# Re-peeled expert-block loops on the Vector and Tensor engines, with the staged-build option removed

A Trainium2 kernel in raw Bass, reviewed for correctness before it was run.

## The reference

~~~python
import numpy as np
import jax
import jax.numpy as jnp
def _softmax(x, axis=-1):
    return jax.nn.softmax(x, axis=axis)
def _gelu(x):
    return jax.nn.gelu(x, approximate=True)
def _silu(x):
    return jax.nn.silu(x)
def _sigmoid(x):
    return jax.nn.sigmoid(x)
def _layernorm(x, axis=-1, eps=1e-05):
    m = jnp.mean(x, axis=axis, keepdims=True)
    v = jnp.var(x, axis=axis, keepdims=True)
    return (x - m) / jnp.sqrt(v + eps)
def _scatter_add(tgt, idx, src, axis=0):
    return tgt.at[idx].add(src)
def _segment_sum(src, seg, n):
    return jax.ops.segment_sum(src, seg, n)
kernel_name = 'mk_macaron_d1_jaxref_r8_aa4001'
def setup_inputs(seed: int=0):
    np.random.seed(seed)
    _w = jnp.asarray
    def _L0_attn_setup():
        import jax, jax.numpy as jnp
        import numpy as np
        B, T, D = (8, 256, 128)
        FF = 4 * D
        EPS = 1e-05
        def layer_norm(x, g, b):
            mu = jnp.mean(x, axis=-1, keepdims=True)
            var = jnp.var(x, axis=-1, keepdims=True)
            return (x - mu) * jax.lax.rsqrt(var + EPS) * g + b
        def token_shift(x):
            return jnp.pad(x, ((0, 0), (1, 0), (0, 0)))[:, :-1]
        def wkv_scan(k, v, time_decay, time_first):
            w = -jnp.exp(time_decay)
            u = time_first
            def step(carry, kv):
                aa, bb, pp = carry
                kt, vt = kv
                ww = u + kt
                p = jnp.maximum(pp, ww)
                e1 = jnp.exp(pp - p)
                e2 = jnp.exp(ww - p)
                out = (e1 * aa + e2 * vt) / (e1 * bb + e2)
                ww2 = pp + w
                p2 = jnp.maximum(ww2, kt)
                e1b = jnp.exp(ww2 - p2)
                e2b = jnp.exp(kt - p2)
                return ((e1b * aa + e2b * vt, e1b * bb + e2b, p2), out)
            z = jnp.zeros((k.shape[0], k.shape[2]), k.dtype)
            init = (z, z, jnp.full_like(z, -1e+38))
            _, outs = jax.lax.scan(step, init, (jnp.moveaxis(k, 1, 0), jnp.moveaxis(v, 1, 0)))
            return jnp.moveaxis(outs, 0, 1)
        key = jax.random.key(seed)
        ks = jax.random.split(key, 20)
        rn = lambda k, s, sc=0.02: jax.random.normal(k, s, jnp.float32) * sc
        return {'x': jax.random.normal(ks[0], (B, T, D), jnp.float32), 'ln1_g': jnp.ones((D,), jnp.float32), 'ln1_b': jnp.zeros((D,), jnp.float32), 'ln2_g': jnp.ones((D,), jnp.float32), 'ln2_b': jnp.zeros((D,), jnp.float32), 'tm_mix_k': jax.random.uniform(ks[1], (D,), jnp.float32), 'tm_mix_v': jax.random.uniform(ks[2], (D,), jnp.float32), 'tm_mix_r': jax.random.uniform(ks[3], (D,), jnp.float32), 'time_decay': rn(ks[4], (D,), 1.0), 'time_first': rn(ks[5], (D,), 0.5), 'wk': rn(ks[6], (D, D)), 'wv': rn(ks[7], (D, D)), 'wr': rn(ks[8], (D, D)), 'wo': rn(ks[9], (D, D)), 'cm_mix_k': jax.random.uniform(ks[10], (D,), jnp.float32), 'cm_mix_r': jax.random.uniform(ks[11], (D,), jnp.float32), 'cwk': rn(ks[12], (D, FF)), 'cwv': rn(ks[13], (FF, D)), 'cwr': rn(ks[14], (D, D))}
    _L0_attn_in = _L0_attn_setup()
    def _L0_ffn_setup():
        import jax, jax.numpy as jnp
        import numpy as np
        E = 16
        H = 128
        F = 256
        TOP_K = 1
        B, S = (2, 128)
        key = jax.random.key(seed)
        ks = jax.random.split(key, 7)
        s = 0.02
        return {'hidden_states': jax.random.normal(ks[0], (B, S, H), jnp.float32), 'w_router': jax.random.normal(ks[1], (E, H), jnp.float32) * s, 'gate_up_proj': jax.random.normal(ks[2], (E, H, 2 * F), jnp.float32) * s, 'down_proj': jax.random.normal(ks[3], (E, F, H), jnp.float32) * s, 'w_gate': jax.random.normal(ks[4], (F, H), jnp.float32) * s, 'w_up': jax.random.normal(ks[5], (F, H), jnp.float32) * s, 'w_down': jax.random.normal(ks[6], (H, F), jnp.float32) * s}
    _L0_ffn_in = _L0_ffn_setup()
    _d = {'L0_attn_x': _L0_attn_in['x'], 'L0_attn_ln1_g': _L0_attn_in['ln1_g'], 'L0_attn_ln1_b': _L0_attn_in['ln1_b'], 'L0_attn_ln2_g': _L0_attn_in['ln2_g'], 'L0_attn_ln2_b': _L0_attn_in['ln2_b'], 'L0_attn_tm_mix_k': _L0_attn_in['tm_mix_k'], 'L0_attn_tm_mix_v': _L0_attn_in['tm_mix_v'], 'L0_attn_tm_mix_r': _L0_attn_in['tm_mix_r'], 'L0_attn_time_decay': _L0_attn_in['time_decay'], 'L0_attn_time_first': _L0_attn_in['time_first'], 'L0_attn_wk': _L0_attn_in['wk'], 'L0_attn_wv': _L0_attn_in['wv'], 'L0_attn_wr': _L0_attn_in['wr'], 'L0_attn_wo': _L0_attn_in['wo'], 'L0_attn_cm_mix_k': _L0_attn_in['cm_mix_k'], 'L0_attn_cm_mix_r': _L0_attn_in['cm_mix_r'], 'L0_attn_cwk': _L0_attn_in['cwk'], 'L0_attn_cwv': _L0_attn_in['cwv'], 'L0_attn_cwr': _L0_attn_in['cwr'], 'L0_ffn_w_router': _L0_ffn_in['w_router'], 'L0_ffn_gate_up_proj': _L0_ffn_in['gate_up_proj'], 'L0_ffn_down_proj': _L0_ffn_in['down_proj'], 'L0_ffn_w_gate': _L0_ffn_in['w_gate'], 'L0_ffn_w_up': _L0_ffn_in['w_up'], 'L0_ffn_w_down': _L0_ffn_in['w_down']}
    _x0 = _d['L0_attn_x']
    _d['L0_attn_x'] = jax.random.normal(jax.random.fold_in(jax.random.key(seed), 1), (4, 512, 128), dtype=_x0.dtype)
    del _x0
    return _d
def reference(L0_attn_x, L0_attn_ln1_g, L0_attn_ln1_b, L0_attn_ln2_g, L0_attn_ln2_b, L0_attn_tm_mix_k, L0_attn_tm_mix_v, L0_attn_tm_mix_r, L0_attn_time_decay, L0_attn_time_first, L0_attn_wk, L0_attn_wv, L0_attn_wr, L0_attn_wo, L0_attn_cm_mix_k, L0_attn_cm_mix_r, L0_attn_cwk, L0_attn_cwv, L0_attn_cwr, L0_ffn_w_router, L0_ffn_gate_up_proj, L0_ffn_down_proj, L0_ffn_w_gate, L0_ffn_w_up, L0_ffn_w_down):
    def _L0_attn_ref(x, ln1_g, ln1_b, ln2_g, ln2_b, tm_mix_k, tm_mix_v, tm_mix_r, time_decay, time_first, wk, wv, wr, wo, cm_mix_k, cm_mix_r, cwk, cwv, cwr):
        import jax, jax.numpy as jnp
        import numpy as np
        B, T, D = (8, 256, 128)
        FF = 4 * D
        EPS = 1e-05
        def layer_norm(x, g, b):
            mu = jnp.mean(x, axis=-1, keepdims=True)
            var = jnp.var(x, axis=-1, keepdims=True)
            return (x - mu) * jax.lax.rsqrt(var + EPS) * g + b
        def token_shift(x):
            return jnp.pad(x, ((0, 0), (1, 0), (0, 0)))[:, :-1]
        def wkv_scan(k, v, time_decay, time_first):
            w = -jnp.exp(time_decay)
            u = time_first
            def step(carry, kv):
                aa, bb, pp = carry
                kt, vt = kv
                ww = u + kt
                p = jnp.maximum(pp, ww)
                e1 = jnp.exp(pp - p)
                e2 = jnp.exp(ww - p)
                out = (e1 * aa + e2 * vt) / (e1 * bb + e2)
                ww2 = pp + w
                p2 = jnp.maximum(ww2, kt)
                e1b = jnp.exp(ww2 - p2)
                e2b = jnp.exp(kt - p2)
                return ((e1b * aa + e2b * vt, e1b * bb + e2b, p2), out)
            z = jnp.zeros((k.shape[0], k.shape[2]), k.dtype)
            init = (z, z, jnp.full_like(z, -1e+38))
            _, outs = jax.lax.scan(step, init, (jnp.moveaxis(k, 1, 0), jnp.moveaxis(v, 1, 0)))
            return jnp.moveaxis(outs, 0, 1)
        h = layer_norm(x, ln1_g, ln1_b)
        hx = token_shift(h)
        k = jnp.einsum('btd,de->bte', h * tm_mix_k + hx * (1.0 - tm_mix_k), wk)
        v = jnp.einsum('btd,de->bte', h * tm_mix_v + hx * (1.0 - tm_mix_v), wv)
        r = jax.nn.sigmoid(jnp.einsum('btd,de->bte', h * tm_mix_r + hx * (1.0 - tm_mix_r), wr))
        wkv = wkv_scan(k, v, time_decay, time_first)
        x = x + jnp.einsum('btd,de->bte', r * wkv, wo)
        h = layer_norm(x, ln2_g, ln2_b)
        hx = token_shift(h)
        kk = jnp.einsum('btd,df->btf', h * cm_mix_k + hx * (1.0 - cm_mix_k), cwk)
        kk = jnp.square(jax.nn.relu(kk))
        rr = jax.nn.sigmoid(jnp.einsum('btd,de->bte', h * cm_mix_r + hx * (1.0 - cm_mix_r), cwr))
        x = x + rr * jnp.einsum('btf,fd->btd', kk, cwv)
        return x
    def _L0_ffn_ref(hidden_states, w_router, gate_up_proj, down_proj, w_gate, w_up, w_down):
        import jax, jax.numpy as jnp
        import numpy as np
        E = 16
        H = 128
        F = 256
        TOP_K = 1
        B, S = (2, 128)
        b, s, h = hidden_states.shape
        x = hidden_states.reshape(-1, h)
        logits = x @ w_router.T
        _, top_idx = jax.lax.top_k(logits, TOP_K)
        mask = jax.nn.one_hot(top_idx, E, dtype=logits.dtype).sum(axis=1)
        scores = jax.nn.sigmoid(logits) * mask
        masked_inputs = scores.T[:, :, None] * x[None, :, :]
        gate_up = jnp.einsum('eth,ehf->etf', masked_inputs, gate_up_proj)
        gate, up = jnp.split(gate_up, 2, axis=-1)
        expert_out = jnp.einsum('etf,efh->eth', up * jax.nn.silu(gate), down_proj)
        shared = jax.nn.silu(x @ w_gate.T) * (x @ w_up.T) @ w_down.T
        out = shared + expert_out.sum(axis=0)
        return out.reshape(b, s, h)
    x = L0_attn_x
    x = x + 0.5 * _L0_ffn_ref(_layernorm(x, axis=-1), L0_ffn_w_router, L0_ffn_gate_up_proj, L0_ffn_down_proj, L0_ffn_w_gate, L0_ffn_w_up, L0_ffn_w_down)
    x = x + _L0_attn_ref(_layernorm(x, axis=-1), L0_attn_ln1_g, L0_attn_ln1_b, L0_attn_ln2_g, L0_attn_ln2_b, L0_attn_tm_mix_k, L0_attn_tm_mix_v, L0_attn_tm_mix_r, L0_attn_time_decay, L0_attn_time_first, L0_attn_wk, L0_attn_wv, L0_attn_wr, L0_attn_wo, L0_attn_cm_mix_k, L0_attn_cm_mix_r, L0_attn_cwk, L0_attn_cwv, L0_attn_cwr)
    x = x + 0.5 * _L0_ffn_ref(_layernorm(x, axis=-1), L0_ffn_w_router, L0_ffn_gate_up_proj, L0_ffn_down_proj, L0_ffn_w_gate, L0_ffn_w_up, L0_ffn_w_down)
    return x
_drawn_inputs = setup_inputs
def setup_inputs(seed=0):
    import zlib
    import numpy as np
    out = dict(_drawn_inputs(seed))
    spreads = {'L0_attn_ln1_g': (1.0, 0.6),
     'L0_attn_ln1_b': (0.0, 0.8),
     'L0_attn_ln2_g': (1.0, 0.6),
     'L0_attn_ln2_b': (0.0, 0.8)}
    factors = {'L0_attn_tm_mix_k': 8.0,
     'L0_attn_tm_mix_v': 8.0,
     'L0_attn_tm_mix_r': 8.0,
     'L0_attn_time_decay': 8.0,
     'L0_attn_time_first': 8.0,
     'L0_attn_wk': 8.0,
     'L0_attn_wv': 7.765,
     'L0_attn_wr': 8.0,
     'L0_attn_wo': 7.893,
     'L0_attn_cm_mix_k': 8.0,
     'L0_attn_cm_mix_r': 8.0,
     'L0_attn_cwk': 8.0,
     'L0_attn_cwv': 8.0,
     'L0_attn_cwr': 8.0,
     'L0_ffn_w_router': 8.0,
     'L0_ffn_gate_up_proj': 8.0,
     'L0_ffn_down_proj': 8.0,
     'L0_ffn_w_gate': 8.0,
     'L0_ffn_w_up': 8.0,
     'L0_ffn_w_down': 8.0}
    for name, (base, spread) in spreads.items():
        noise = np.random.default_rng([zlib.crc32(name.encode()), seed]).standard_normal(out[name].shape)
        drawn = base * np.exp(spread * noise) if base else spread * noise
        out[name] = jnp.asarray(drawn.astype(out[name].dtype))
    for name, factor in factors.items():
        out[name] = (out[name] * factor).astype(out[name].dtype)
    return out
~~~

## The kernel before

This version passed the check below.

Parts that the change does not touch are left out, as marked.

~~~python
from contextlib import ExitStack
import concourse.bass as bass
from concourse import mybir
ALU = mybir.AluOpType
ACT = mybir.ActivationFunctionType
AX = mybir.AxisListType
F32 = mybir.dt.float32
BF16 = mybir.dt.bfloat16
I32 = mybir.dt.int32
P = 128
EPS = 1e-5
ROUND = float(2 ** 23)
LOWEST = -1e38
def macaron_kernel(nc, t_in, out, upto=4):
    x_in = t_in["L0_attn_x"]
    NB, T, D = x_in.shape
    assert D == P and T % P == 0
    J = T // P
    NT = NB * J
    E, _, F2 = t_in["L0_ffn_gate_up_proj"].shape
    FM = F2 // 2
    FC = FM // P
    FS = t_in["L0_ffn_w_gate"].shape[0]
    SC = FS // P
    CF = t_in["L0_attn_cwk"].shape[1]
    CC = CF // P
    NBLK = NT + E - 1
    WMIX = ("k", "v", "r")
    KD = 2
    ctx = ExitStack()
    with ctx:
        def sb(name, shape, dt=F32):
            return ctx.enter_context(nc.sbuf_tensor(name, shape, dt))
        def sem(name):
            return ctx.enter_context(nc.semaphore(name))
        bank = [ctx.enter_context(nc.psum_tensor(f"bank{i}", [P, 512], F32)) for i in range(8)]
        slots_dram = nc.dram_tensor("slots_dram", [NBLK * P, D], F32, kind="Internal").ap()
        moe_dram = nc.dram_tensor("moe_dram", [NBLK * P, D], F32, kind="Internal").ap()
        gate_up = sb("gate_up", [P, E, F2])
        down = sb("down", [P, E, FC, D])
        w_gate_raw = sb("w_gate_raw", [P, SC, D])
        w_up_raw = sb("w_up_raw", [P, SC, D])
# ... lines 43 to 55 left out
        VEC = ["ln1_g", "ln1_b", "ln2_g", "ln2_b", "tm_mix_k", "tm_mix_v", "tm_mix_r",
               "time_decay", "time_first", "cm_mix_k", "cm_mix_r"]
        vec = {v: sb(v, [P, 1]) for v in VEC}
        one_minus = sb("one_minus", [P, 3])
        decay_exp = sb("decay_exp", [P, 1])
        decay = sb("decay", [P, 1])
        decay_row = sb("decay_row", [P, T])
# ... lines 63 to 71 left out
        X = sb("X", [P, NT, D])
# ... lines 73 to 95 left out
        slot_f = sb("slot_f", [P, NT])
        slot = sb("slot", [P, NT], I32)
        past = sb("past", [1, NBLK, E - 1])
        block_expert_f = sb("block_expert_f", [1, NBLK])
# ... lines 100 to 102 left out
        NXB = 4
# ... lines 104 to 107 left out
        maT = [sb(f"maT{i}", [P, FC, P]) for i in range(2)]
        yb = [sb(f"yb{i}", [P, D]) for i in range(NXB)]
        def tiles(ap, b):
            return ap[:, J * b:J * b + J, :]
        def flat(ap, b):
            return ap[:, J * b:J * b + J, :].rearrange("p t d -> p (t d)")
        def two(name, shape):
            return [sb(f"{name}{i}", shape) for i in range(2)]
        a_stats = two("a_stats", [P, J, 6])
        a_mv = two("a_mv", [P, J, 2])
# ... lines 118 to 151 left out
        s_wmoe = sem("s_wmoe")
        s_watt = sem("s_watt")
        s_zero_set = sem("s_zero_set")
        s_zeroed = sem("s_zeroed")
# ... lines 156 to 181 left out
        s_sres = sem("s_sres")
        s_xb = [sem(f"s_xb{i}") for i in range(NXB)]
        s_xbTp = sem("s_xbTp")
        s_xbT = sem("s_xbT")
        s_mgu = sem("s_mgu")
        s_mg = sem("s_mg")
        s_ma = sem("s_ma")
        s_maTp = sem("s_maTp")
        s_maT = sem("s_maT")
        s_my = sem("s_my")
        s_yb = sem("s_yb")
        s_yst = [sem(f"s_yst{i}") for i in range(NXB)]
        s_yg = [sem(f"s_yg{b}") for b in range(NB)]
        s_x1 = sem("s_x1")
        s_out = sem("s_out")
        ATT = ["a_stats", "a_mv", "a_veps", "a_rstd", "a_norm", "h1Tp", "h1T", "k", "v", "r", "th_r", "peak",
               "d_now", "d_out", "d_old", "d_neg", "d_pos", "e2b", "e1b", "e2", "e1", "kv", "aa", "bb",
               "num_new", "num_old", "den_old", "den", "num", "rden", "wkv", "rw", "wo", "x2", "c_stats",
               "c_mv", "c_veps", "c_rstd", "h2", "h2Tp", "h2T", "dh", "mix_k", "mix_r", "cwk", "pos_kk",
               "kk_d", "kk_g", "rr", "th_rr", "cwv", "x12", "rcv", "x_att"]
        sa = {n: sem("s_" + n + "_a") for n in ATT}
        s_edge = sem("s_edge")
        s_omix = sem("s_omix")
        s_wmix = sem("s_wmix")
        s_dexp = sem("s_dexp")
        s_prep = sem("s_prep")
        x_dram = x_in.rearrange("b (t p) d -> b p t d", p=P)
        out_dram = out.rearrange("b (t p) d -> b p t d", p=P)
        def after(v, n):
            return v * n
        block = ctx.enter_context(nc.Block())
        @block.sync
        def _(sp):
            for b in range(NB):
                sp.dma_start(tiles(X, b), x_dram[b]).then_inc(s_x[b], 16)
                if b == 0:
                    sp.dma_start(w_router_raw[:, :], t_in["L0_ffn_w_router"]).then_inc(s_wsh, 16)
                    sp.dma_start(w_gate_raw[:, :, :], t_in["L0_ffn_w_gate"].rearrange(
                        "(c p) d -> p c d", p=P)).then_inc(s_wsh, 16)
                    sp.dma_start(w_up_raw[:, :, :], t_in["L0_ffn_w_up"].rearrange(
                        "(c p) d -> p c d", p=P)).then_inc(s_wsh, 16)
                    sp.dma_start(w_down_raw[:, :], t_in["L0_ffn_w_down"]).then_inc(s_wsh, 16)
            sp.wait_ge(s_zero_set, 1)
            q = 0
            while q < NBLK * P:
                n = min(8 * P, NBLK * P - q)
                sp.dma_start(slots_dram[q:q + n, :].rearrange("(p r) d -> p (r d)", p=P),
                             zero_rows[:, :n // P * D]).then_inc(s_zeroed, 16)
                q += n
            for e in range(0, E, 4):
                sp.dma_start(gate_up[:, e:e + 4, :], t_in["L0_ffn_gate_up_proj"][e:e + 4].rearrange(
                    "e h f -> h e f")).then_inc(s_wmoe, 16)
                sp.dma_start(down[:, e:e + 4, :, :], t_in["L0_ffn_down_proj"][e:e + 4].rearrange(
                    "e (c p) d -> p e c d", p=P)).then_inc(s_wmoe, 16)
            for v in VEC:
                sp.dma_start(vec[v][:, :], t_in["L0_attn_" + v].rearrange("(p a) -> p a", a=1)
                             ).then_inc(s_watt, 16)
            for m in WMIX:
                sp.dma_start(w_tm[m][:, :], t_in["L0_attn_w" + m]).then_inc(s_watt, 16)
            sp.dma_start(wo[:, :], t_in["L0_attn_wo"]).then_inc(s_watt, 16)
            sp.dma_start(cwk[:, :], t_in["L0_attn_cwk"]).then_inc(s_watt, 16)
            sp.dma_start(cwr[:, :], t_in["L0_attn_cwr"]).then_inc(s_watt, 16)
            sp.dma_start(cwv[:, :, :], t_in["L0_attn_cwv"].rearrange("(c p) d -> p c d", p=P)
                         ).then_inc(s_watt, 16)
            def load_block(n, i):
                sp.dma_start(xb[n % NXB][:, :], slots_dram[bass.ts(i, P), :]).then_inc(s_xb[n % NXB], 16)
            def run_blocks(v):
                sp.wait_ge(s_scat, 16 * NT * (v + 1))
                o = v * NBLK
                for i in range(NXB):
                    if v:
                        sp.wait_ge(s_xbTp, o + i - NXB + 1)
                    load_block(o + i, i)
                loops = (NBLK - NXB) // NXB
                with sp.Fori(0, loops) as r:
                    for k in range(NXB):
                        sp.wait_ge(s_xbTp, r * NXB + (o + k + 1))
                        load_block(o + k, r * NXB + (NXB + k))
                for i in range(NXB * (loops + 1), NBLK):
                    sp.wait_ge(s_xbTp, o + i - NXB + 1)
                    load_block(o + i, i)
            run_blocks(0)
            if upto > 2:
                run_blocks(1)
            for b in range(NB):
                if upto == 2:
                    sp.wait_ge(sa["x_att"], b + 1)
                else:
                    sp.wait_ge(s_x1, b + 1 if upto <= 1 else NB + b + 1)
                sp.dma_start(out_dram[b], tiles(X, b)).then_inc(s_out, 16)
            sp.wait_ge(s_out, 16 * NB)
        @block.gpsimd
        def _(g):
            g.memset(zero_rows[:, :], 0.0).then_inc(s_zero_set, 1)
            g.memset(ident[:, :], 0.0).then_inc(s_cmem, 1)
            g.memset(before[:, :], 1.0).then_inc(s_cmem, 1)
            g.memset(carry[:, :, :], 1.0).then_inc(s_cmem, 1)
            g.memset(ones[:, :], 1.0).then_inc(s_const, 1)
            g.memset(half_neg[:, :], -0.5).then_inc(s_const, 1)
            g.memset(ones_row[:, :], 1.0).then_inc(s_const, 1)
            g.memset(block_end[:, :], 0.0).then_inc(s_const, 1)
            g.iota(rank[:, :], pattern=[[-1, E]], base=E, channel_multiplier=0,
                   allow_small_or_imprecise_dtypes=True).then_inc(s_const, 1)
            g.iota(block_no[:, :], pattern=[[1, NBLK]], base=0, channel_multiplier=0,
                   allow_small_or_imprecise_dtypes=True).then_inc(s_const, 1)
            g.wait_ge(s_cmem, 3)
            g.affine_select(out=ident[:, :], in_=ident[:, :], compare_op=ALU.not_equal, fill=1.0,
                            base=0, pattern=[[-1, P]], channel_multiplier=1).then_inc(s_const, 1)
            g.affine_select(out=before[:, :], in_=before[:, :], compare_op=ALU.is_gt, fill=0.0,
                            base=0, pattern=[[1, P]], channel_multiplier=-1).then_inc(s_const, 1)
            g.affine_select(out=carry[:, :, :], in_=carry[:, :, :], compare_op=ALU.is_gt, fill=0.0,
                            base=0, pattern=[[0, E], [1, NT]], channel_multiplier=0
                            ).then_inc(s_const, 1)
            def rsqrt_ffn(v):
                for b in range(NB):
                    n = v * NB + b + 1
                    g.wait_ge(s_mv, n)
# ... lines 299 to 301 left out
                    g.tensor_tensor(rstd[:, J * b:J * b + J], veps[:, J * b:J * b + J],
                                    half_neg[:, 0:J], ALU.pow).then_inc(s_rstd, 1)
            def scatter(v):
                if v == 0:
                    g.wait_ge(s_zeroed, 16 * ((NBLK + 7) // 8))
                g.wait_ge(s_slot, v + 1)
                for b in range(NB):
                    g.wait_ge(s_xs, v * NB + b + 1)
                    for t in range(J * b, J * b + J):
                        g.indirect_dma_start(
                            out=slots_dram, out_offset=bass.IndirectOffsetOnAxis(ap=slot[:, t:t + 1], axis=0),
                            in_=xs[:, t, :], in_offset=None).then_inc(s_scat, 16)
            def gather(v):
                for k in range(NXB):
                    g.wait_ge(s_yst[k], 16 * len([i for i in range((v + 1) * NBLK) if i % NXB == k]))
                for t in range(NT):
                    g.indirect_dma_start(
                        out=yg[:, t, :], out_offset=None, in_=moe_dram,
                        in_offset=bass.IndirectOffsetOnAxis(ap=slot[:, t:t + 1], axis=0)
                    ).then_inc(s_yg[t // J], 16)
            def rwkv():
                def rstd_in(b):
                    i, n = b % 2, b + 1
# ... lines 325 to 388 left out
                def two_inputs(b):
                    i, n = b % 2, b + 1
                    g.wait_ge(sa["x2"], n)
                    g.tensor_tensor(flat(X, b), flat(X, b), x2[i][:, :, :].rearrange("p t d -> p (t d)"),
                                    ALU.add).then_inc(sa["x12"], 1)
                for b in range(NB + 1):
                    if b < NB:
                        rstd_in(b)
                    if b:
                        rstd_mid(b - 1)
                    if b < NB:
                        differences(b)
                    if b:
                        change(b - 1)
                        two_inputs(b - 1)
                        squares(b - 1)
                    if b < NB:
                        old_parts(b)
            for i in range(2):
                g.memset(h1T[i][:, 0:1], 0.0)
                g.memset(h2T[i][:, 0:1], 0.0)
                g.memset(aa[i][:, 0:1], 0.0)
                g.memset(bb[i][:, 0:1], 0.0)
                last = g.memset(peak[i][:, 0:1], LOWEST)
            last.then_inc(s_edge, 1)
            rsqrt_ffn(0)
            scatter(0)
            gather(0)
            if upto > 1:
                rwkv()
            if upto > 2:
                rsqrt_ffn(1)
                scatter(1)
                gather(1)
        @block.scalar
        def _(a):
            a.wait_ge(s_wtp, 1)
            a.copy(w_gateT[:, :, :].rearrange("p c f -> p (c f)"), bank[2][:, 0:FS])
            a.copy(w_upT[:, :, :].rearrange("p c f -> p (c f)"), bank[3][:, 0:FS])
            a.copy(w_downT[:, :, :].rearrange("p c d -> p (c d)"), bank[4][:, 0:SC * D])
            a.copy(w_routerT[:, :], bank[5][:, 0:E]).then_inc(s_wt, 1)
            def ffn_front(v):
                for b in range(NB):
                    a.wait_ge(s_xnTp, v * NB + b + 1)
                    a.copy(xnT[:, b, :], bank[b % 2][:, :]).then_inc(s_xnT, 1)
                a.wait_ge(s_best, v + 1)
                a.activation(th_score[:, :], best[:, :], ACT.Tanh, scale=0.5).then_inc(s_thsc, 1)
                for b in range(NB):
                    if b == 0:
                        a.wait_ge(s_score, v + 1)
                    if v:
                        a.wait_ge(s_x1, NB * v)
                    for t in range(J * b, J * b + J):
                        i = a.activation(xs[:, t, :], xn[:, t, :], ACT.Copy, scale=score[:, t:t + 1])
                    i.then_inc(s_xs, 1)
                for b in range(NB):
                    for c in range(SC):
                        n = (v * NB + b) * SC + c
                        a.wait_ge(s_sgu, n + 1)
                        if n >= SC:
                            a.wait_ge(s_sact, n + 1 - SC)
                        a.activation(sg[c][:, :], bank[2 + 2 * c][:, :], ACT.Silu).then_inc(s_ssilu, 1)
            def moe(v):
# ... lines 452 to 464 left out
                def store(i, k):
                    a.wait_ge(s_yb, v * NBLK + i + 1)
                    a.dma_start(moe_dram[bass.ts(i, P), :], yb[k % NXB][:, :]
                                ).then_inc(s_yst[k % NXB], 16)
                o = v * NBLK
                LAG = 3
# ... lines 471 to 474 left out
                store(0, o)
                first = LAG + 1
                loops = (NBLK - first) // NXB
                with a.Fori(0, loops) as r:
                    for k in range(NXB):
                        i = r * NXB + (first + k)
                        silu(i, o + first + k)
                        turn(i - 1, o + first + k - 1)
                        store(i - LAG, o + first + k - LAG)
                for i in range(first + loops * NXB, NBLK + LAG):
                    if i < NBLK:
                        silu(i, o + i)
                    if i <= NBLK:
                        turn(i - 1, o + i - 1)
                    store(i - LAG, o + i - LAG)
            def rwkv():
                def exp_row(b, name, out_, in_, scale=1.0, bias=0.0):
                    a.activation(out_[b % 2][:, :], in_[b % 2][:, :], ACT.Exp, scale=scale, bias=bias
                                 ).then_inc(sa[name], 1)
                def turned_in(b):
                    i, n = b % 2, b + 1
                    a.wait_ge(sa["h1Tp"], n)
                    if b == 0:
                        a.wait_ge(s_watt, 16 * (len(VEC) + 7))
                        a.wait_ge(s_edge, 1)
                    if b >= 2:
                        a.wait_ge(sa["r"], b - 1)
                    a.activation(h1T[i][:, 1:T + 1], bank[0][:, :], ACT.Identity,
                                 scale=vec["ln1_g"][:, 0:1], bias=vec["ln1_b"][:, 0:1]
                                 ).then_inc(sa["h1T"], 1)
                def turned_mid(b):
# ... lines 506 to 509 left out
                    a.activation(h2T[i][:, 1:T + 1], bank[5][:, :], ACT.Identity,
                                 scale=vec["ln2_g"][:, 0:1], bias=vec["ln2_b"][:, 0:1]
                                 ).then_inc(sa["h2T"], 1)
                def state_exps(b):
# ... lines 514 to 533 left out
                    a.activation(th_r[b % 2][:, :], bank[3][:, :], ACT.Tanh, scale=0.5
                                 ).then_inc(sa["th_r"], 1)
                def relus(b):
                    for c in range(CC):
                        a.wait_ge(sa["cwk"], CC * b + c + 1)
                        if b >= 1:
                            a.wait_ge(sa["cwv"], b)
                        a.activation(kk[c][:, :], bank[6 + c % 2][:, :], ACT.Relu
                                     ).then_inc(sa["pos_kk"], 1)
                def gate(b):
                    a.wait_ge(sa["rr"], b + 1)
                    if b >= 2:
                        a.wait_ge(sa["rcv"], b - 1)
                    a.activation(th_rr[b % 2][:, :], bank[4][:, :], ACT.Tanh, scale=0.5
                                 ).then_inc(sa["th_rr"], 1)
                for b in range(NB + 1):
                    if b < NB:
                        turned_in(b)
                    if b:
                        turned_mid(b - 1)
                    if b < NB:
                        state_exps(b)
                        out_exps(b)
                    if b:
                        relus(b - 1)
                        gate(b - 1)
            ffn_front(0)
            moe(0)
            if upto > 1:
                a.wait_ge(s_watt, 16 * (len(VEC) + 7))
                a.activation(decay_exp[:, :], vec["time_decay"][:, :], ACT.Exp).then_inc(s_dexp, 1)
                rwkv()
            if upto > 2:
                ffn_front(1)
                moe(1)
        @block.vector
        def _(d):
            def norm_ffn(v, b):
                n = v * NB + b + 1
                if v == 0:
                    d.wait_ge(s_x[b], 16)
                else:
                    d.wait_ge(sa["x_att"], b + 1)
                for t in range(J * b, J * b + J):
                    i = d.bn_stats(stats[:, t, :], X[:, t, :])
                i.then_inc(s_stats, 1)
                d.wait_ge(s_stats, n)
                for t in range(J * b, J * b + J):
                    i = d.bn_aggr(mv[:, t, :], stats[:, t, :])
                i.then_inc(s_mv, 1)
            def scale_ffn(v, b):
                d.wait_ge(s_rstd, v * NB + b + 1)
                for t in range(J * b, J * b + J):
                    i = d.tensor_scalar(xn[:, t, :], X[:, t, :], mv[:, t, 0:1], rstd[:, t:t + 1],
                                        ALU.subtract, ALU.mult)
                i.then_inc(s_xn, 1)
            def route(v):
                c = [v * 12]
                def done(ins):
                    c[0] += 1
                    ins.then_inc(s_rt, 1)
                    d.wait_ge(s_rt, c[0])
                logit = bank[7][:, 0:NT * E].rearrange("p (t e) -> p t e", e=E)
# ... lines 597 to 628 left out
                done(d.tensor_reduce(slot_f[:, :], slot_sel[:, :, :], AX.X, ALU.add))
                d.tensor_copy(slot[:, :], slot_f[:, :]).then_inc(s_slot, 1)
                assert c[0] == 12 * (v + 1), c
                d.tensor_tensor(past[:, :, :],
# ... lines 633 to 653 left out
                    act_chunk(b, 0)
                    if b:
                        residual(b - 1)
                    act_chunk(b, 1)
                residual(NB - 1)
            def moe(v):
                def xT(i, k):
                    n = v * NBLK + i
                    d.wait_ge(s_xbTp, n + 1)
                    if not isinstance(i, int) or n >= 2:
                        d.wait_ge(s_mgu, n - 1)
                    d.tensor_copy(xbT[k % 2][:, :], bank[k % 2][:, 0:P]
                                  ).then_inc(s_xbT, 1)
                def gate(i, k):
                    n = v * NBLK + i
                    d.wait_ge(s_mg, n + 1)
                    if not isinstance(i, int) or n >= 2:
                        d.wait_ge(s_maTp, n - 1)
                    d.tensor_tensor(ma[k % 2][:, :], mg[k % 2][:, :], bank[2 + k % 2][:, FM:2 * FM],
                                    ALU.mult).then_inc(s_ma, 1)
                def y(i, k):
                    n = v * NBLK + i
                    d.wait_ge(s_my, n + 1)
                    if n >= NXB:
                        d.wait_ge(s_yst[k % NXB], 16 * (n // NXB))
                    d.tensor_scalar(yb[k % NXB][:, :], bank[6 + k % 2][:, 0:P], 0.5,
                                    None, ALU.mult).then_inc(s_yb, 1)
                o = v * NBLK
                for i in range(-2, 2):
                    if i + 2 < NBLK:
                        xT(i + 2, o + i + 2)
                    if 0 <= i:
                        gate(i, o + i)
                    if i >= 2:
                        y(i - 2, o + i - 2)
                full = (NBLK - 4) // 4 * 4
                with d.Fori(0, full // 4) as r:
                    for k in range(4):
                        i = r * 4 + (2 + k)
                        xT(i + 2, o + k + 4)
                        gate(i, o + k + 2)
                        d.wait_ge(s_my, i + (o - 1))
                        d.wait_ge(s_yst[(o + k) % NXB], r * 16 + 16 * ((o + k) // NXB))
                        d.tensor_scalar(yb[(o + k) % NXB][:, :],
                                        bank[6 + (o + k) % 2][:, 0:P], 0.5,
                                        None, ALU.mult).then_inc(s_yb, 1)
                for i in range(2 + full, NBLK + 2):
                    if i + 2 < NBLK:
                        xT(i + 2, o + i + 2)
                    if i < NBLK:
                        gate(i, o + i)
                    y(i - 2, o + i - 2)
            def ffn(v):
                for b in range(NB):
                    norm_ffn(v, b)
                    if b:
                        scale_ffn(v, b - 1)
                scale_ffn(v, NB - 1)
                route(v)
                shared(v)
                moe(v)
            def add_moe(v):
                for b in range(NB):
                    d.wait_ge(s_yg[b], 16 * J * (v + 1))
                    d.tensor_tensor(flat(X, b), flat(X, b), flat(yg, b), ALU.add).then_inc(s_x1, 1)
            def prepare():
                d.wait_ge(s_watt, 16 * (len(VEC) + 7))
                for j, m in enumerate(WMIX):
                    i = d.tensor_scalar(one_minus[:, j:j + 1], vec["tm_mix_" + m][:, :], -1.0, 1.0,
                                        ALU.mult, ALU.add)
                i.then_inc(s_omix, 1)
                d.wait_ge(s_omix, 1)
                for j, m in enumerate(WMIX):
                    d.tensor_scalar(w_now[m][:, :], w_tm[m][:, :], vec["tm_mix_" + m][:, 0:1], None, ALU.mult)
                    i = d.tensor_scalar(w_prev[m][:, :], w_tm[m][:, :], one_minus[:, j:j + 1], None, ALU.mult)
                i.then_inc(s_wmix, 1)
            def prepare_decay():
                d.wait_ge(s_dexp, 1)
                d.tensor_scalar(decay[:, :], decay_exp[:, :], -1.0, None, ALU.mult).then_inc(s_prep, 1)
                d.wait_ge(s_prep, 1)
                d.tensor_copy(decay_row[:, :], decay[:, 0:1].to_broadcast([P, T])).then_inc(s_prep, 1)
                d.wait_ge(s_prep, 2)
            def rwkv():
                def wait(name, n):
                    if n > 0:
                        d.wait_ge(sa[name], n)
                def inputs(b):
                    i, n = b % 2, b + 1
                    d.wait_ge(s_yg[b], 16 * J)
                    d.tensor_tensor(flat(X, b), flat(X, b), flat(yg, b), ALU.add).then_inc(s_x1, 1)
                    d.wait_ge(s_x1, n)
                    for j in range(J):
                        m = d.bn_stats(a_stats[i][:, j, :], X[:, J * b + j, :])
# ... lines 747 to 787 left out
                def peaks(b):
# ... lines 789 to 800 left out
                    d.scalar_tensor_tensor(out=d_out[i][:, :], in0=bank[1][:, :],
                                           scalar=vec["time_first"][:, 0:1], in1=peak[i][:, 0:T],
                                           op0=ALU.add, op1=ALU.subtract).then_inc(sa["d_out"], 1)
                def mixes(b):
# ... lines 805 to 807 left out
                    d.scalar_tensor_tensor(out=mix_k[i][:, :], in0=dh[i][:, :],
                                           scalar=vec["cm_mix_k"][:, 0:1], in1=h2T[i][:, 0:T],
                                           op0=ALU.mult, op1=ALU.add).then_inc(sa["mix_k"], 1)
                    wait("rr", b - 1)
                    d.scalar_tensor_tensor(out=mix_r[i][:, :], in0=dh[i][:, :],
                                           scalar=vec["cm_mix_r"][:, 0:1], in1=h2T[i][:, 0:T],
                                           op0=ALU.mult, op1=ALU.add).then_inc(sa["mix_r"], 1)
                def states(b):
# ... lines 816 to 853 left out
                def outputs(b):
# ... lines 855 to 859 left out
                                           ).then_inc(sa["rcv"], 1)
                    d.wait_ge(sa["rcv"], n)
                    d.wait_ge(sa["x12"], n)
                    d.scalar_tensor_tensor(out=flat(X, b), in0=th_rr[i][:, :], scalar=0.5,
                                           in1=flat(X, b), op0=ALU.mult, op1=ALU.add
                                           ).then_inc(sa["x_att"], 1)
                for b in range(NB + 1):
                    if b < NB:
                        inputs(b)
                    if b:
                        mid(b - 1)
                    if b < NB:
                        norm_in(b)
                    if b:
                        norm_mid(b - 1)
                    if b < NB:
                        peaks(b)
                    if b:
                        mixes(b - 1)
                    if b < NB:
                        states(b)
                    if b:
                        squares(b - 1)
                    if b < NB:
                        divide(b)
                    if b:
                        outputs(b - 1)
            ffn(0)
            if upto == 1:
                add_moe(0)
            else:
                prepare()
                rwkv()
            if upto > 2:
                ffn(1)
                add_moe(1)
        @block.tensor
        def _(t):
            t.wait_ge(s_const, 9)
            t.wait_ge(s_wsh, 64)
            for c in range(SC):
                t.transpose(bank[2][:, c * P:c * P + P], w_gate_raw[:, c, :], ident[:, :])
                t.transpose(bank[3][:, c * P:c * P + P], w_up_raw[:, c, :], ident[:, :])
                t.transpose(bank[4][:, c * P:c * P + P], w_down_raw[:, c * P:c * P + P], ident[:, :])
            t.transpose(bank[5][:, 0:E], w_router_raw[:, :], ident[0:E, 0:E]).then_inc(s_wtp, 1)
            def front(v):
                def turn(b):
                    t.wait_ge(s_xn, v * NB + b + 1)
                    if v * NB + b >= 2:
                        t.wait_ge(s_xnT, v * NB + b - 1)
                    for j in range(J):
                        m = t.transpose(bank[b % 2][:, j * P:j * P + P], xn[:, J * b + j, :], ident[:, :])
                    m.then_inc(s_xnTp, 1)
                def router(b):
                    t.wait_ge(s_xnT, v * NB + b + 1)
                    if v == 0 and b == 0:
                        t.wait_ge(s_wt, 1)
                    for j in range(J):
                        k = J * b + j
                        m = t.matmul(bank[7][:, k * E:k * E + E], xnT[:, b, j * P:j * P + P],
                                     w_routerT[:, :], start=True, stop=True)
                    m.then_inc(s_logit, 1)
                if v:
                    t.wait_ge(s_xbT, v * NBLK)
# ... lines 924 to 960 left out
            def moe(v):
# ... lines 962 to 981 left out
                    for c in range(FC):
                        m = t.transpose(bank[4 + k % 2][:, c * P:c * P + P], ma[k % 2][:, c * P:c * P + P], ident[:, :])
                    m.then_inc(s_maTp, 1)
                def down_block(i, k, e):
                    n = v * NBLK + i
                    t.wait_ge(s_maT, n + 1)
                    if not isinstance(i, int) or n >= 2:
                        t.wait_ge(s_yb, n - 1)
                    for c in range(FC):
                        m = t.matmul(bank[6 + k % 2][:, 0:P], maT[k % 2][:, c, :],
                                     down[:, e, c, :], start=(c == 0), stop=(c == FC - 1))
                    m.then_inc(s_my, 1)
                def expert(i):
                    return t.value_load(block_expert[0:1, bass.ds(i, 1)], min_val=0, max_val=E - 1)
                t.wait_ge(s_bexp, 3 * v + 3)
                t.wait_ge(s_sres, (v + 1) * NB)
                if v == 0:
                    t.wait_ge(s_wmoe, 16 * 2 * (E // 4))
                o = v * NBLK
                def slot_static(i):
                    if 0 <= i + 2 < NBLK:
                        turn_x(i + 2, o + i + 2)
                    if 0 <= i + 1 < NBLK:
                        gate_up_block(i + 1, o + i + 1, expert(i + 1))
                    if 0 <= i < NBLK:
                        turn_a(i, o + i)
                    if 0 <= i - 1 < NBLK:
                        down_block(i - 1, o + i - 1, expert(i - 1))
                FIRST = 2
                full = (NBLK - 2 - FIRST) // NXB * NXB
                for i in range(-2, FIRST):
                    slot_static(i)
                with t.Fori(0, full // NXB) as r:
                    for k in range(NXB):
                        i = r * NXB + (FIRST + k)
                        ahead = o + FIRST + k + 2
                        t.wait_ge(s_xb[ahead % NXB], r * 16 + 16 * (ahead // NXB + 1))
                        t.wait_ge(s_xbT, i + (o + 1))
                        t.transpose(bank[ahead % 2][:, 0:P],
                                    xb[ahead % NXB][:, :], ident[:, :]).then_inc(s_xbTp, 1)
                        gate_up_block(i + 1, ahead - 1, expert(i + 1))
                        turn_a(i, ahead - 2)
                        down_block(i - 1, ahead - 3, expert(i - 1))
                for i in range(FIRST + full, NBLK + 1):
                    slot_static(i)
            def ffn(v):
                front(v)
                shared(v)
                moe(v)
            def rwkv():
                def wait(name, n):
                    if n > 0:
                        t.wait_ge(sa[name], n)
                def turn(b, bank_, src, name):
                    for j in range(J):
                        m = t.transpose(bank_[:, j * P:j * P + P], src[b % 2][:, j, :], ident[:, :])
                    m.then_inc(sa[name], 1)
# ... lines 1039 to 1069 left out
                    m.then_inc(sa["rr"], 1)
                    t.wait_ge(sa["kk_d"], KD * (b + 1))
                    t.wait_ge(sa["kk_g"], (CC - KD) * (b + 1))
                    t.wait_ge(sa["h2T"], b + 1)
                    for j in range(J):
                        for c in range(CC):
                            m = t.matmul(bank[5][:, j * P:j * P + P], kk[c][:, j * P:j * P + P],
                                         cwv[:, c, :], start=(c == 0), stop=(c == CC - 1))
                    m.then_inc(sa["cwv"], 1)
                def project(b):
                    t.wait_ge(sa["rw"], b + 1)
                    wait("th_rr", b)
                    for j in range(J):
                        m = t.matmul(bank[4][:, j * P:j * P + P], rw[b % 2][:, j * P:j * P + P], wo[:, :],
                                     start=True, stop=True)
                    m.then_inc(sa["wo"], 1)
                for b in range(NB + 1):
                    if b < NB:
                        turn_in(b)
                    if b:
                        turn_mid(b - 1)
                    if b < NB:
                        kvr(b)
                    if b:
                        channel(b - 1)
                    if b < NB:
                        project(b)
            ffn(0)
            if upto > 1:
                rwkv()
            if upto > 2:
                ffn(1)
_INS = ["L0_attn_x", "L0_attn_ln1_g", "L0_attn_ln1_b", "L0_attn_ln2_g", "L0_attn_ln2_b",
        "L0_attn_tm_mix_k", "L0_attn_tm_mix_v", "L0_attn_tm_mix_r", "L0_attn_time_decay",
        "L0_attn_time_first", "L0_attn_wk", "L0_attn_wv", "L0_attn_wr", "L0_attn_wo",
        "L0_attn_cm_mix_k", "L0_attn_cm_mix_r", "L0_attn_cwk", "L0_attn_cwv", "L0_attn_cwr",
        "L0_ffn_w_router", "L0_ffn_gate_up_proj", "L0_ffn_down_proj", "L0_ffn_w_gate",
        "L0_ffn_w_up", "L0_ffn_w_down"]
def kernel(**inputs):
    import numpy as _np
    import concourse.bacc as _bacc
    from concourse import mybir as _mybir
    from concourse.bass_utils import run_bass_kernel_spmd as _run
    nc = _bacc.Bacc("TRN2", target_bir_lowering=False, num_devices=1)
    arrays, args = {}, {}
    for name in _INS:
        a = _np.ascontiguousarray(inputs[name])
        arrays[f"in_{name}_dram"] = a
        args[name] = nc.dram_tensor(f"in_{name}_dram", a.shape, _mybir.dt.from_np(a.dtype),
                                    kind="ExternalInput").ap()
    shape = inputs["L0_attn_x"].shape
    out = nc.dram_tensor("out_0_dram", shape, _mybir.dt.float32, kind="ExternalOutput").ap()
    macaron_kernel(nc, args, out)
    r = _run(nc, [arrays], core_ids=[0])
    return r.results[0]["out_0_dram"]
~~~

## The change

The kernel drops its partial-build parameter `upto`, so each engine always emits the whole program: first FFN, RWKV block, second FFN. The Vector engine's expert-block pipeline is rewritten around one `slot(i)` helper shared by prologue and epilogue. Its prologue is lengthened so that the runtime loop starts only when every stage, including the output scaling, is in steady state. The Tensor engine peels one more slot before its loop in the same spirit.

~~~diff
--- before.py
+++ after.py
@@ -10,9 +10,9 @@
 P = 128
 EPS = 1e-5
 ROUND = float(2 ** 23)
 LOWEST = -1e38
-def macaron_kernel(nc, t_in, out, upto=4):
+def macaron_kernel(nc, t_in, out):
     x_in = t_in["L0_attn_x"]
     NB, T, D = x_in.shape
     assert D == P and T % P == 0
     J = T // P
@@ -206,10 +206,8 @@
         s_dexp = sem("s_dexp")
         s_prep = sem("s_prep")
         x_dram = x_in.rearrange("b (t p) d -> b p t d", p=P)
         out_dram = out.rearrange("b (t p) d -> b p t d", p=P)
-        def after(v, n):
-            return v * n
         block = ctx.enter_context(nc.Block())
         @block.sync
         def _(sp):
             for b in range(NB):
@@ -260,15 +258,11 @@
                 for i in range(NXB * (loops + 1), NBLK):
                     sp.wait_ge(s_xbTp, o + i - NXB + 1)
                     load_block(o + i, i)
             run_blocks(0)
-            if upto > 2:
-                run_blocks(1)
+            run_blocks(1)
             for b in range(NB):
-                if upto == 2:
-                    sp.wait_ge(sa["x_att"], b + 1)
-                else:
-                    sp.wait_ge(s_x1, b + 1 if upto <= 1 else NB + b + 1)
+                sp.wait_ge(s_x1, NB + b + 1)
                 sp.dma_start(out_dram[b], tiles(X, b)).then_inc(s_out, 16)
             sp.wait_ge(s_out, 16 * NB)
         @block.gpsimd
         def _(g):
@@ -413,14 +407,12 @@
             last.then_inc(s_edge, 1)
             rsqrt_ffn(0)
             scatter(0)
             gather(0)
-            if upto > 1:
-                rwkv()
-            if upto > 2:
-                rsqrt_ffn(1)
-                scatter(1)
-                gather(1)
+            rwkv()
+            rsqrt_ffn(1)
+            scatter(1)
+            gather(1)
         @block.scalar
         def _(a):
             a.wait_ge(s_wtp, 1)
             a.copy(w_gateT[:, :, :].rearrange("p c f -> p (c f)"), bank[2][:, 0:FS])
@@ -558,15 +550,13 @@
                         relus(b - 1)
                         gate(b - 1)
             ffn_front(0)
             moe(0)
-            if upto > 1:
-                a.wait_ge(s_watt, 16 * (len(VEC) + 7))
-                a.activation(decay_exp[:, :], vec["time_decay"][:, :], ACT.Exp).then_inc(s_dexp, 1)
-                rwkv()
-            if upto > 2:
-                ffn_front(1)
-                moe(1)
+            a.wait_ge(s_watt, 16 * (len(VEC) + 7))
+            a.activation(decay_exp[:, :], vec["time_decay"][:, :], ACT.Exp).then_inc(s_dexp, 1)
+            rwkv()
+            ffn_front(1)
+            moe(1)
         @block.vector
         def _(d):
             def norm_ffn(v, b):
                 n = v * NB + b + 1
@@ -678,32 +668,31 @@
                         d.wait_ge(s_yst[k % NXB], 16 * (n // NXB))
                     d.tensor_scalar(yb[k % NXB][:, :], bank[6 + k % 2][:, 0:P], 0.5,
                                     None, ALU.mult).then_inc(s_yb, 1)
                 o = v * NBLK
-                for i in range(-2, 2):
+                def slot(i):
                     if i + 2 < NBLK:
                         xT(i + 2, o + i + 2)
-                    if 0 <= i:
+                    if 0 <= i < NBLK:
                         gate(i, o + i)
                     if i >= 2:
                         y(i - 2, o + i - 2)
-                full = (NBLK - 4) // 4 * 4
-                with d.Fori(0, full // 4) as r:
-                    for k in range(4):
-                        i = r * 4 + (2 + k)
-                        xT(i + 2, o + k + 4)
-                        gate(i, o + k + 2)
+                first = NXB + 2
+                loops = (NBLK - 2 - first) // NXB
+                for i in range(-2, first):
+                    slot(i)
+                with d.Fori(0, loops) as r:
+                    for k in range(NXB):
+                        i = r * NXB + (first + k)
+                        n = o + first + k
+                        xT(i + 2, n + 2)
+                        gate(i, n)
                         d.wait_ge(s_my, i + (o - 1))
-                        d.wait_ge(s_yst[(o + k) % NXB], r * 16 + 16 * ((o + k) // NXB))
-                        d.tensor_scalar(yb[(o + k) % NXB][:, :],
-                                        bank[6 + (o + k) % 2][:, 0:P], 0.5,
+                        d.wait_ge(s_yst[(n - 2) % NXB], r * 16 + 16 * ((n - 2) // NXB))
+                        d.tensor_scalar(yb[(n - 2) % NXB][:, :], bank[6 + n % 2][:, 0:P], 0.5,
                                         None, ALU.mult).then_inc(s_yb, 1)
-                for i in range(2 + full, NBLK + 2):
-                    if i + 2 < NBLK:
-                        xT(i + 2, o + i + 2)
-                    if i < NBLK:
-                        gate(i, o + i)
-                    y(i - 2, o + i - 2)
+                for i in range(first + loops * NXB, NBLK + 2):
+                    slot(i)
             def ffn(v):
                 for b in range(NB):
                     norm_ffn(v, b)
                     if b:
@@ -884,16 +873,12 @@
                         divide(b)
                     if b:
                         outputs(b - 1)
             ffn(0)
-            if upto == 1:
-                add_moe(0)
-            else:
-                prepare()
-                rwkv()
-            if upto > 2:
-                ffn(1)
-                add_moe(1)
+            prepare()
+            rwkv()
+            ffn(1)
+            add_moe(1)
         @block.tensor
         def _(t):
             t.wait_ge(s_const, 9)
             t.wait_ge(s_wsh, 64)
@@ -1006,9 +991,9 @@
                     if 0 <= i < NBLK:
                         turn_a(i, o + i)
                     if 0 <= i - 1 < NBLK:
                         down_block(i - 1, o + i - 1, expert(i - 1))
-                FIRST = 2
+                FIRST = 3
                 full = (NBLK - 2 - FIRST) // NXB * NXB
                 for i in range(-2, FIRST):
                     slot_static(i)
                 with t.Fori(0, full // NXB) as r:
@@ -1094,12 +1079,10 @@
                         channel(b - 1)
                     if b < NB:
                         project(b)
             ffn(0)
-            if upto > 1:
-                rwkv()
-            if upto > 2:
-                ffn(1)
+            rwkv()
+            ffn(1)
 _INS = ["L0_attn_x", "L0_attn_ln1_g", "L0_attn_ln1_b", "L0_attn_ln2_g", "L0_attn_ln2_b",
         "L0_attn_tm_mix_k", "L0_attn_tm_mix_v", "L0_attn_tm_mix_r", "L0_attn_time_decay",
         "L0_attn_time_first", "L0_attn_wk", "L0_attn_wv", "L0_attn_wr", "L0_attn_wo",
         "L0_attn_cm_mix_k", "L0_attn_cm_mix_r", "L0_attn_cwk", "L0_attn_cwv", "L0_attn_cwr",
~~~

## The check

The check is the build for the chip, then a run in the instruction-level simulator with its race detector on. The run must end, and the outputs must be finite and agree with the reference within bounds. The ways it can end:

A. it passes
B. a data race: two accesses to the same memory (SBUF, PSUM or DRAM) that nothing orders, a PSUM bank conflict among them
C. a semaphore race: a wait that different increments can meet, or an increment or clear that is not ordered with a wait and can change what the wait sees
D. deadlock or hang: instructions wait on each other for ever, whether the build finds the cycle, the simulator stops, or the run times out
E. NaN or inf turns up in an output or on the way
F. wrong values: finite, but they differ from the reference by more than the check allows
G. a read of memory that was never written or still holds another tile's data, or an access out of bounds
H. the build refuses the kernel: no space, an operand or instruction that the hardware rules do not allow, or a check of the builder such as low-precision accumulation
I. the chip stops the program with an error

## The review, before the run

Sizes: NB=4, J=4, NT=16, E=16, NBLK=31, NXB=4. `o` is 0 for the first pass and 31 for the second.

**Vector trip coverage.** `first = NXB + 2` is 6 and `loops = (NBLK - 2 - first) // NXB` is 23//4 = 5. Static slots run -2..5, the loop covers i=6..25, and the epilogue is `range(26, 33)`.
- `xT` covers 0..7, 8..27, 28..30.
- `gate` covers 0..5, 6..25, 26..30.
- `y` covers 0..3, 4..23, 24..30.

Each totals 31, with no gap or repeat. The order within a slot is still xT, gate, y, so the Vector instruction sequence is the old one and no new cross-engine cycle appears.

**Vector loop waits.** The block scaled in a trip is o+i-2 = 4r+(n-2), with `n = o + first + k`.
- `d.wait_ge(s_my, i + (o - 1))` equals that block's number plus one, as in `y`.
- `d.wait_ge(s_yst[(n - 2) % NXB], r * 16 + 16 * ((n - 2) // NXB))` equals 16*(block//4). For v=0, r=0, k=0, block 4 waits for 16 on `s_yst[0]`, which is block 0's store. For v=1, block 35 waits for 128 on `s_yst[3]`, the stores of blocks 3..31.
- `bank[6 + n % 2]` has the same parity as n-2, so it matches `down_block`'s bank.
- `xT(i + 2, n + 2)` and `gate(i, n)` pass buffer numbers congruent to the true block modulo 4.

**Static `y`.** For v=0, blocks 0..3 skip the store wait, because `n >= NXB` is false. The old loop waited for zero there, so nothing is lost. For v=1, block 31 waits for 112 on `s_yst[3]`, exactly the seven stores of blocks 3..27.

**Store semaphores.** `y` waits for the previous store from its `yb` buffer, and `store` waits on `s_yb`. Only one DMA per `s_yst` element is therefore in flight. The Trainium skill's DMA page warns against two transfers sharing a count, and that does not occur here.

**Tensor trip coverage.** `FIRST = 3` gives `full` = 26//4*4 = 24. Static slots are -2..2, the loop covers i=3..26, and the epilogue is 27..31.
- `turn_x`: 0..4, 5..28, 29..30.
- `gate_up_block`: 0..3, 4..27, 28..30.
- `turn_a`: 0..2, 3..26, 27..30.
- `down_block`: 0..1, 2..25, 26..30.

All reach 31 in the old order.

**Tensor loop waits.** `ahead = o + FIRST + k + 2`, and the true block is 4r+ahead. The `s_xb` wait, `r * 16 + 16 * (ahead // NXB + 1)`, counts exactly that buffer's loads. `t.wait_ge(s_xbT, i + (o + 1))` requires the copy two blocks earlier, which frees `bank[ahead % 2]`. `ahead - 1`, `ahead - 2` and `ahead - 3` match blocks o+i+1, o+i and o+i-1.

**Newly static Tensor slot, i=2.** For v=0, `down_block(1)` skips its `s_yb` wait because n=1. The former dynamic wait was for 0, so this is equivalent. For v=1, n=32 and it waits for 31. Total static Tensor slots stay at ten, so the number of `value_load` sites is unchanged.

**PSUM.** Every bank hand-off keeps its semaphore, so the bank-and-quadrant exclusion on the Trainium skill's PSUM page is met as before.

**Names.** `def slot(i)` shadows the int32 tile `slot` only inside the Vector `moe`, which never uses the tile. `route` and the GPSIMD code still see the outer one. `kernel` calls `macaron_kernel(nc, args, out)`, matching the new signature.

**Staging removal.** The default was `upto=4`, so every kept statement is the branch already taken. The output wait `s_x1 >= NB + b + 1` is the old final case.

**Numerics, shapes, initialisation.** No operand, dtype or arithmetic changes.

**Least trusted place.** The deletion of `after` and `upto` depends on the omitted lines not using them. No visible line still does. The omitted `turn_x` body must also handle static block 4. The old epilogue already sent static blocks 28..30 through it, and the old second-pass prologue sent global blocks 31..34.

Chances: A 0.93, B 0.015, C 0.01, D 0.01, E 0.002, F 0.006, G 0.004, H 0.02, I 0.003.

Forecast: A

## The result

The version passed the check.

## Why

With the default `upto=4`, every branch that was kept is one the old program already took. What remains is where two runtime loops begin. As far as the printed lines show, each engine still does the same block work in the same order; the split between static slots and `Fori` trips moved, and a few first-pass waits for zero were dropped with it.

**Vector waits.** With `first` = 6, `loops` = 5 and `n = o + first + k`, a trip scales block 4r+n-2. `d.wait_ge(s_yst[(n - 2) % NXB], r * 16 + 16 * ((n - 2) // NXB))` therefore asks for every earlier store from that `yb` buffer. In the first pass at r=0, k=0, block 4 asks for 16 on `s_yst[0]`, which is block 0's store.

The old trips began at block 0 and used `(o + k) // NXB`. Keeping that quotient after moving the start by four blocks would have left the buffer index correct, since it is taken modulo 4. The count would have been 16 too small. Block 4 would then wait for 0 and could overwrite `yb[0]` while block 0's store still reads it, which is a race.

**The wait on the matmul.** `d.wait_ge(s_my, i + (o - 1))` needs no change, because `i` itself now starts at 6. It equals the scaled block's number plus one, so `bank[6 + n % 2]` is read only after its `down_block` has finished.

**Static `y`.** It now serves blocks 0 to 3 of each pass. In the first pass `if n >= NXB:` skips a wait that the old loop made for zero. In the second pass block 31 waits for 112 on `s_yst[3]`, the seven stores of blocks 3 to 27.

**Tensor parity.** `FIRST` went from 2 to 3, an odd step, so every two-way bank choice and four-way `xb` choice shifts. They stay right because `ahead = o + FIRST + k + 2` is derived from `FIRST`, as is `i`. Had `ahead` held a literal `o + k + 4`, the first trip of the first pass would have read `xb[0]` for block 5, whose data is loaded into `xb[1]`. `s_xb[1]` must reach 32 for block 5, from blocks 1 and 5, and the wait yields that.

**Tensor slot 2.** It is now static. `down_block(1)` in the first pass skips its `s_yb` wait, where the old loop waited for 0. In the second pass n is 32 and it waits for 31, which is the evacuation of block 30 from the same bank.

**Coverage.** Vector slots are -2..5, 6..25 and 26..32. Tensor slots are -2..2, 3..26 and 27..31. Each stage runs 31 times, so later totals such as `t.wait_ge(s_xbT, v * NBLK)` and the store counts in `gather` are still met. A prologue longer by one slot with an unmoved loop start and trip count would have issued that slot's stages twice and put the semaphores they raise ahead of the block numbers.

**The name `slot`.** `def slot(i)` sits inside the Vector `moe`. One level higher it would have replaced the int32 tile that `route` writes with `slot[:, :]`, and the build would have failed.

Both versions passed the check, which agrees with this reading. The evidence does not isolate any single wait: no version with one altered is shown, and the slips above are not run. The bodies of `turn_x` and `gate_up_block` and the start of `turn_a` are left out, so their handling of the newly static blocks rests on the pass.

## On a chip

No chip run is shown, so timing and behaviour on the device are open. The Trainium skill's PSUM page says two engines accessing one bank and quadrant at the same time raise an error on the chip; the semaphore hand-offs in the code are what keep them apart, and the simulator pass is the only run shown that tests them.

## The review in hindsight

The forecast was right. The deciding step was to turn each symbolic loop wait into a true block number. The review wrote "The block scaled in a trip is o+i-2 = 4r+(n-2)" and then checked the `s_yst` count against the stores of that buffer in both passes.

It also counted every stage to 31 on both engines and noticed that the first-pass waits which disappeared had been waits for zero. Together these show the executed order and the effective waits unchanged in the visible code. The concern about omitted lines was placed correctly: `turn_x` and any remaining use of `upto` could not be read, and the pass closed that point.

## What to carry to other kernels

When a loop's start is moved into a longer prologue, recompute three things from the new first trip: the buffer index, the bank parity and the semaphore count. If the old constants are kept, a shift by a multiple of the buffer count leaves the index right while the count goes wrong, and an odd shift makes the parity wrong. Deriving all of them from one start constant, as `ahead` and `n` do here, keeps them together. Check also that waits dropped by a static guard were waits for zero.
